# A change to a kernel

A Trainium2 kernel in raw Bass. Each change is traced through the code before it is run; then its result is given, and at the end why.

## The inputs

From the reference program:

~~~python
kernel_name = 'mk_adaln_attn_ffn_d2_seqx_r8_a56a9b'
~~~

The reference program's inputs, by name, type and shape:

~~~text
x: float32 [4, 256, 128]
cond_512: float32 [4, 64]
itok_BxS_0_999: int32 [4, 256]
itok_BxS_0_4: int32 [4, 256]
cond_64: float32 [4, 64]
fside_Bx32_0: float32 [4, 32]
mask_BxS_ik0: int32 [4, 256]
L0_cond_W_dec: float32 [64, 3870]
L0_cond_b_dec: float32 [3870]
L0_cond_V: float32 [30, 128]
L0_attn_Wq: float32 [128, 128]
L0_attn_bq: float32 [128]
L0_attn_Wk: float32 [128, 128]
L0_attn_bk: float32 [128]
L0_attn_Wv: float32 [128, 128]
L0_attn_bv: float32 [128]
L0_attn_Wproj: float32 [16, 128]
L0_attn_log_bandwidth: float32 [16]
L0_cond2_pw_g: float32 [125, 128]
L0_cond2_pw_b: float32 [125, 128]
L0_cond2_cp_g: float32 [5, 128]
L0_cond2_cp_b: float32 [5, 128]
L0_cond2_tm_g: float32 [5, 128]
L0_cond2_tm_b: float32 [5, 128]
L0_cond2_ms_g: float32 [3, 128]
L0_cond2_ms_b: float32 [3, 128]
L0_cond2_mem_W1: float32 [64, 128]
L0_cond2_mem_b1: float32 [128]
L0_cond2_mem_W2: float32 [128, 128]
L0_cond2_mem_b2: float32 [128]
L0_cond2_mem_g: float32 [128]
L0_cond2_mem_be: float32 [128]
L0_cond2_noi_W1: float32 [64, 128]
L0_cond2_noi_b1: float32 [128]
L0_cond2_noi_W2: float32 [128, 128]
L0_cond2_noi_b2: float32 [128]
L0_cond2_noi_g: float32 [128]
L0_cond2_noi_be: float32 [128]
L0_cond2_res_W1: float32 [32, 128]
L0_cond2_res_b1: float32 [128]
L0_cond2_res_W2: float32 [128, 128]
L0_cond2_res_b2: float32 [128]
L0_cond2_res_g: float32 [128]
L0_cond2_res_be: float32 [128]
L0_cond2_int_W1: float32 [768, 128]
L0_cond2_int_b1: float32 [128]
L0_cond2_int_W2: float32 [128, 128]
L0_cond2_int_b2: float32 [128]
L0_cond2_int_g: float32 [128]
L0_cond2_int_be: float32 [128]
L0_cond2_aw: float32 [6]
L0_ffn_W_in: float32 [128, 512]
L0_ffn_b_in: float32 [512]
L0_ffn_W_out: float32 [512, 128]
L0_ffn_b_out: float32 [128]
L1_cond_weight: float32 [128, 128]
L1_cond_bias: float32 [128]
L1_cond_affine_w: float32 [128, 64]
L1_cond_affine_b: float32 [128]
L1_attn_Wq: float32 [128, 128]
L1_attn_bq: float32 [128]
L1_attn_Wk: float32 [128, 128]
L1_attn_bk: float32 [128]
L1_attn_Wv: float32 [128, 128]
L1_attn_bv: float32 [128]
L1_attn_Wp: float32 [128, 128]
L1_attn_bp: float32 [128]
L1_attn_lambda_q1: float32 [8, 1, 8]
L1_attn_lambda_k1: float32 [8, 1, 8]
L1_attn_lambda_q2: float32 [8, 1, 8]
L1_attn_lambda_k2: float32 [8, 1, 8]
L1_cond2_k_aff_w: float32 [128, 64]
L1_cond2_k_aff_b: float32 [128]
L1_cond2_k_w: float32 [128, 128]
L1_cond2_k_b: float32 [128]
L1_cond2_o_aff_w: float32 [128, 64]
L1_cond2_o_aff_b: float32 [128]
L1_cond2_o_w: float32 [128, 128]
L1_cond2_o_b: float32 [128]
L1_ffn_wqkv: float32 [2, 128, 1536]
L1_ffn_q_scale: float32 [2, 64]
L1_ffn_k_scale: float32 [2, 64]
L1_ffn_wo: float32 [2, 512, 128]
L1_ffn_ln_g: float32 [2, 128]
L1_ffn_ln_b: float32 [2, 128]
L1_ffn_w1: float32 [2, 128, 682]
L1_ffn_b1: float32 [2, 682]
L1_ffn_w2: float32 [2, 341, 128]
L1_ffn_b2: float32 [2, 128]
~~~

## The kernel

This version passes the check below. Parts that the changes do not touch are left out, as marked.

~~~python
from contextlib import ExitStack
import numpy as np
import concourse.bass as bass
from concourse import mybir
F32 = mybir.dt.float32
BF16 = mybir.dt.bfloat16
I32 = mybir.dt.int32
ALU = mybir.AluOpType
ACT = mybir.ActivationFunctionType
AX = mybir.AxisListType
P = 128
B, S = 4, 256
TOK = B * S
NT = TOK // P
H = 16
HD = P // H
KDEC = 30
BANK = 512
DEPTH = 2
LH, LD = 8, 64
WIN = 64
FF = 512
HID = P * 4 * 2 // 3
GT = (HID + P - 1) // P
# ... lines 25 to 28 left out
PACKS = [
# ... lines 30 to 35 left out
    + [("st_b1", 3), ("st_b2", 3), ("st_g", 3), ("st_be", 3)]
    + [("pw", 2 * P), ("cp", 2 * P), ("tm", 2 * P), ("ms", 2 * P), ("iota", 1)]
# ... lines 38 to 44 stand in the diff
     ] * DEPTH + [[("cosq", S), ("sinq", S), ("cosk", S), ("sink", S), ("pair", 2)]]
ROPE = len(PACKS) - 1
LAYER0 = ROPE - DEPTH
def pack_columns():
    at, widths = {}, []
# ... lines 50 to 53 left out
            c += width
        widths.append(c)
# ... lines 56 to 62 stand in the diff
            "prepared_pe": ("st_hidden", "st_out", "st_mean", "st_var", "int_bias_product", "win_q_product",
                            "style_product", "demod_product"),
            "prepared_act": ("bw_exp", "bw_ln", "w6_exp", "st_exp", "st_ln", "st_rstd", "lam_exp"),
# ... lines 66 to 71 stand in the diff
        def sem(name):
            name = place[name][0] if name in place else name
            if name not in sems:
                sems[name] = ctx.enter_context(nc.semaphore(name))
            return sems[name]
        def prepared(step):
            return sem(step), place[step][1]
        def sb(name, shape, dt=F32):
            return ctx.enter_context(nc.sbuf_tensor(name, shape, dt))
        arena = sb("arena", [P, ARENA])
        def at(first, count, rows=P):
            return arena[0:rows, first:first + count]
        wt = [at(12 * TOK, WIDTHS[0])] + [sb(f"pack{n}_sb", [P, WIDTHS[n]]) for n in range(1, len(PACKS))]
        def w(name, layer=None, rows=P):
            if layer is not None:
                n = LAYER0 + layer
            else:
                n = next(n for n in range(len(PACKS)) if (n, name) in COLS)
            c, width = COLS[n, name]
            return wt[n][0:rows, c:c + width]
        ps = ctx.enter_context(nc.psum_tensor("ps", [P, 8 * BANK], F32))
        def banks(first, count=2):
            return ps[:, first * BANK:(first + count) * BANK]
        halves = [slice(0, BANK), slice(BANK, TOK)]
        tile = [slice(t * P, (t + 1) * P) for t in range(NT)]
        bat = [slice(b * S, (b + 1) * S) for b in range(B)]
        x1T = sb("x1T", [P, TOK])
        x2T = sb("x2T", [P, TOK])
        x3T = sb("x3T", [P, TOK])
        fT = x1T
        idt = w("ident")
        meanm = w("mean")
# ... lines 104 to 110 stand in the diff
            return sm[0:rows, used[0] - n:used[0]]
        def rep(ap, shape):
            return ap.to_broadcast(shape)
        mm = nc.tensor.matmul
        links = [0]
        def chained(dve):
            def link(ins):
                links[0] += 1
                ins.then_inc(sem("dve_chain"), 1)
                dve.wait_ge(sem("dve_chain"), links[0])
# ... lines 121 to 133 left out
            pe.wait_ge(sem("u_ready"), 2)
# ... lines 135 to 149 left out
                              ALU.add).then_inc(sem("u_ready"), 1)
        def act_decode(act):
            act.wait_ge(sem("u_ready"), 2)
# ... lines 153 to 161 left out
        sel_bf = sb("sel_bf", [96, H], BF16)
        qT, kT = at(2 * TOK, TOK), at(3 * TOK, TOK)
        v_tok = at(4 * TOK, TOK)
        z_all, z_rest = at(5 * TOK, TOK, 96), at(6 * TOK, TOK, 96)
# ... lines 166 to 169 left out
        z_parts = sb("z_parts", [96, TOK], BF16)
# ... lines 171 to 174 left out
        BY_ACT = 6
# ... lines 176 to 179 left out
        def pe_bump(pe, before):
            for n in range(2):
                pe.wait_ge(sem("h_ready"), n + 1)
                if n == 0:
                    pe.wait_ge(sem("u_ready"), 2)
# ... lines 185 to 187 left out
                mm(banks(2)[:, halves[n]], w("wk"), hT[:, halves[n]], start=True, stop=True).then_inc(sem("k_product"), 1)
# ... lines 189 to 201 left out
            for t in range(NT):
                nc.tensor.transpose(banks(2, 1)[:, t * H:(t + 1) * H], zk_raw[:, tile[t]],
                                    idt[0:H, 0:H]).then_inc(sem("zk_product"), 1)
# ... lines 205 to 211 stand in the diff
                if h >= 2:
                    pe.wait_ge(sem("bump_act"), BY_ACT * (h - 1))
                    pe.wait_ge(sem("bump_dve"), (8 - BY_ACT) * (h - 1))
                one_head = rep(sel_bf[:, h:h + 1], [96, P])
# ... lines 216 to 219 left out
            def average(h):
                pe.wait_ge(sem("bump_ready"), h + 1)
                if h == 0:
                    pe.wait_ge(sem("demod_ln"), 3)
                    pe.wait_ge(*prepared("int_bias"))
# ... lines 225 to 245 left out
        def act_bump_main(act, before):
# ... lines 247 to 252 left out
            for h in range(H):
# ... lines 254 to 258 left out
                for b, jt in CHUNKS[:BY_ACT]:
                    act.activation(bump[h % 2][:, (2 * b + jt) * S:(2 * b + jt + 1) * S],
                                   zq_of(h, b), ACT.Abs,
                                   bias=zk_neg[:, (2 * b + jt) * H + h:(2 * b + jt) * H + h + 1]
                                   ).then_inc(sem("bump_act"), 1)
        def dve_bump(dve):
# ... lines 265 to 274 left out
            dve.wait_ge(*prepared("bw_ln"))
            link(dve.tensor_tensor(bw_tmp[2], bw_tmp[2], bw_tmp[0], ALU.add))
            link(dve.reciprocal(inv_bw, bw_tmp[2]))
        def dve_bump_main(dve, before):
# ... lines 279 to 284 left out
            dve.tensor_tensor(v_tok.rearrange("p (t c) -> p t c", t=NT),
                              banks(6).rearrange("p (t c) -> p t c", t=NT),
                              rep(w("bv").unsqueeze(1), [P, NT, P]), ALU.add).then_inc(sem("v_ready"), 1)
            for x in range(2):
                dve.wait_ge(sem("z_product"), x + 1)
                dve.tensor_copy(z_pair[:, x * P:(x + 1) * P], banks(x, 1)[:, 0:P]).then_inc(sem("z_pair_ready"), 1)
# ... lines 291 to 305 stand in the diff
                              rep(inv_bw[:, 1:1 + H].unsqueeze(1), [P, NT, H]), ALU.mult).then_inc(sem("zk_ready"), 1)
# ... lines 307 to 309 left out
            for h in range(H):
# ... lines 311 to 315 left out
                for b, jt in CHUNKS[BY_ACT:]:
                    dve.tensor_scalar(bump[h % 2][:, (2 * b + jt) * S:(2 * b + jt + 1) * S],
                                      zq_of(h, b),
                                      zk[:, (2 * b + jt) * H + h:(2 * b + jt) * H + h + 1], None,
                                      ALU.subtract).then_inc(sem("bump_dve"), 1)
                dve.wait_ge(sem("bump_dve"), (8 - BY_ACT) * (h + 1))
                part = bump[h % 2][:, BY_ACT * S:8 * S].bitcast(I32)
# ... lines 323 to 329 left out
            dve.tensor_tensor(x1T[:], banks(0), x_in, ALU.add).then_inc(sem("x1_ready"), 1)
# ... lines 331 to 337 left out
        def act_norm(act, u):
            for n in range(2):
                act.wait_ge(sem("ln_centred"), 2 * u + n + 1)
                act.activation(ln_s[:, halves[n]], ln_c[:, halves[n]], ACT.Square).then_inc(sem("ln_square"), 1)
            for n in range(2):
                act.wait_ge(sem("ln_var"), 2 * u + n + 1)
                act.activation(ln_n[:, halves[n]], banks(2)[:, halves[n]], ACT.Ln, bias=eps_ln).then_inc(sem("ln_log"), 1)
                act.wait_ge(sem("ln_log"), 2 * u + n + 1)
                act.activation(ln_s[:, halves[n]], ln_n[:, halves[n]], ACT.Exp, scale=-0.5).then_inc(sem("ln_rstd"), 1)
        def dve_norm(dve, u, src, dst, name):
            for n in range(2):
                dve.wait_ge(sem("ln_mean"), 2 * u + n + 1)
                dve.tensor_tensor(ln_c[:, halves[n]], src[:, halves[n]], banks(0)[:, halves[n]],
                                  ALU.subtract).then_inc(sem("ln_centred"), 1)
            for n in range(2):
                dve.wait_ge(sem("ln_rstd"), 2 * u + n + 1)
                dve.wait_ge(sem("ln_centred"), 2 * u + n + 1)
# ... lines 355 to 357 left out
        ids_i = at(8 * TOK, 3 * TOK).bitcast(I32)
# ... lines 359 to 365 stand in the diff
        int_w = at(19 * TOK, 6 * P)
        int_mnr = at(20 * TOK, P)
        int_bias = small(B)
# ... lines 369 to 372 left out
        def pe_states(pe):
# ... lines 374 to 380 left out
            pe.wait_ge(*prepared("st_act"))
# ... lines 382 to 404 left out
        def dve_states(dve):
# ... lines 406 to 438 left out
            dve.wait_ge(*prepared("int_bias_product"))
# ... lines 440 to 446 left out
        def pe_adaln(pe):
            def gather(i):
# ... lines 449 to 451 left out
                for part in range(2):
                    for n in range(2):
                        last = mm(banks(4 + 2 * part)[:, halves[n]], w(name, rows=rows)[:, part * P:(part + 1) * P],
# ... lines 455 to 461 stand in the diff
            gather(1)
# ... lines 463 to 466 left out
            pe.wait_ge(sem("ln_centred"), 4)
            parts = [(int_mnr, x1T, None), (int_w[:, P:2 * P], tn, "t_norm_ready"),
                     (int_w[:, 5 * P:6 * P], sn, "s_norm_ready"), (int_w[:, 0:P], h2, "h2_ready")]
            for i, (wi, src, ready) in enumerate(parts):
                if ready:
                    pe.wait_ge(sem(ready), 1)
                for n in range(2):
                    last = mm(banks(0)[:, halves[n]], wi, src[:, halves[n]], start=(i == 0), stop=(i == 3),
                              skip_group_check=True)
            last.then_inc(sem("int_product"), 1)
# ... lines 477 to 483 left out
        def act_adaln(act):
            act_norm(act, 0)
            act_norm(act, 1)
            act.wait_ge(sem("int_product"), 1)
            act.wait_ge(*prepared("int_bias"))
            for b in range(B):
                act.activation(zmid[:, bat[b]], banks(0)[:, bat[b]], ACT.Silu,
                               bias=int_bias[:, b:b + 1]).then_inc(sem("int_act"), 1)
            for n in range(2):
                act.wait_ge(sem("int_product2"), n + 1)
                act.activation(z2[:, halves[n]], banks(2)[:, halves[n]], ACT.Identity,
                               bias=w("int_b2")).then_inc(sem("z2_ready"), 1)
            act_norm(act, 2)
        def dve_adaln(dve):
# ... lines 498 to 510 left out
            dve_norm(dve, 2, z2, cT, "c_norm")
            dve.wait_ge(sem("c_norm"), 2)
            dve.tensor_scalar(cT, cT, w("int_g"), w("int_be"), ALU.mult, ALU.add).then_inc(sem("c_ready"), 1)
# ... lines 514 to 520 stand in the diff
        amax = small(1 + NF)
        amax_one, amax_row = small(1, 1), small(1, 1)
        q_scale = [small(3), small(3)]
# ... lines 524 to 527 left out
        def dve_quantise_weights(dve):
            link = chained(dve)
            wi, wo = (w(k).rearrange("p (f c) -> p f c", f=NF) for k in ("win_T", "wout"))
            dve.tensor_copy(ident_bf[:], idt).then_inc(sem("ident_bf_ready"), 1)
# ... lines 532 to 544 left out
                last = dve.tensor_scalar(wout_sim[:, tile[f]], w("wout")[:, tile[f]], wout_scale[:, f:f + 1],
                                         ROUND, ALU.mult, ALU.add)
# ... lines 547 to 622 left out
                                     ALU.add).then_inc(sem("x2_ready"), 1)
# ... lines 624 to 637 left out
            last.then_inc(sem("demod_product"), 1)
        def act_modulation(act):
            act.wait_ge(*prepared("demod_product"))
            for i in range(3):
                act.activation(demod_ln[i], banks(6, 1)[:, 16 + i * B:16 + (i + 1) * B], ACT.Ln,
                               bias=eps_mod).then_inc(sem("demod_ln"), 1)
# ... lines 644 to 667 left out
        def dve_modulated(dve, i, first, dst, name):
            for b in range(B):
# ... lines 670 to 763 stand in the diff
            for n in range(2):
# ... lines 765 to 782 stand in the diff
        def dve_lambda(dve):
# ... lines 784 to 786 left out
            link(dve.tensor_reduce(lam_s, lam_p.rearrange("p (h d) -> p h d", d=HD), AX.X, ALU.add))
            dve.tensor_scalar(lam_s, lam_s, 5.0, None, ALU.min).then_inc(sem("lam_sum"), 1)
            dve.wait_ge(*prepared("lam_exp"))
# ... lines 790 to 828 stand in the diff
                                     ALU.add).then_inc(sem("cat_ready"), 1)
            dve.wait_ge(sem("diff_product"), 2)
            dve.scalar_tensor_tensor(x3T[:], banks(2), w("apb"), x2T[:], ALU.add, ALU.add).then_inc(sem("x3_ready"), 1)
# ... lines 832 to 838 left out
        g_m, g_den = small(NT * H), small(NT * H)
        g_av = [at((9 + i) * TOK, TOK) for i in range(4)]
# ... lines 841 to 849 stand in the diff
            for d in range(H):
# ... lines 851 to 857 left out
        def act_token(act):
            act.wait_ge(sem("kx_T"), 1)
            src = banks(2).rearrange("p (t h c) -> p t h c", t=NT, h=H)
            act.activation(kxv[:, :, 0:H, :], src, ACT.Copy).then_inc(sem("kx_ready"), 1)
            act.activation(kxv[:, :, H:HX, :], src[:, :, 0:H - 1, :], ACT.Copy).then_inc(sem("kx_ready"), 1)
            act.wait_ge(sem("g_scores"), HALF + 1)
# ... lines 864 to 870 stand in the diff
        def pool_token(pool):
            pool.wait_ge(sem("kx_ready"), 2)
            for d in range(HALF + 1):
                if d >= 2:
# ... lines 875 to 881 stand in the diff
            if d >= 4:
# ... lines 883 to 886 left out
        def dve_token(dve):
# ... lines 888 to 899 left out
            dve.tensor_tensor(s3, s3, rep(g_m.unsqueeze(2), [P, NT * H, H]), ALU.subtract).then_inc(sem("g_shifted"), 1)
            dve.wait_ge(sem("g_exp"), 1)
# ... lines 902 to 908 stand in the diff
            dve.wait_ge(sem("o_product"), 1)
            dve_modulated(dve, 2, 0, fT, "f_ready")
# ... lines 911 to 939 left out
        def dve_shift(dve, dst, src, name):
            first, rest, _ = shifted(dst)
# ... lines 942 to 954 left out
                    last = mm(banks(6, 1)[:, t * H + 2 * j:t * H + 2 * j + 2], l_sq[j % 2][:, tile[t]], w("pair"),
                              start=True, stop=True)
# ... lines 957 to 996 left out
            def scores(u):
                t, hg = LUNITS[u]
                if u >= 2:
                    pe.wait_ge(sem("l_probs_ready"), lu + u - 1)
                n = KEYS if t % 2 else P
                k0 = (t + 1) * P - n
                for i in range(4):
                    j, half = 2 * hg + i // 2, i % 2
                    o = (2 * (u % 2) + half) * BANK + (i // 2) * KEYS
                    mm(ps[:, o:o + n], qkT[j][64 * half:64 * half + 64, tile[t]],
                       qkT[4 + j][64 * half:64 * half + 64, k0:k0 + n], start=True, stop=False,
                       tile_position=(64 * half, 0), skip_group_check=True)
                    last = mm(ps[:, o:o + n], ident_bf[:], tri_sb[:, KEYS - n:KEYS], start=False, stop=True,
                              skip_group_check=True)
                last.then_inc(sem("l_scores"), 1)
            def turn(u):
                pe.wait_ge(sem("l_probs_ready"), lu + u + 1)
                if lu + u >= 1:
                    pe.wait_ge(sem("l_probsT_ready"), 2 * (lu + u))
                for i in range(4):
                    for c in range(2):
                        last = nc.tensor.transpose(banks(4)[:, (2 * i + c) * P:(2 * i + c + 1) * P],
                                                   l_probs[u % 2][:, (2 * i + c) * P:(2 * i + c + 1) * P], idt)
                last.then_inc(sem("l_turned"), 1)
            def values(u):
                t, hg = LUNITS[u]
                pe.wait_ge(sem("l_probsT_ready"), 2 * (lu + u) + 2)
                if lu + u >= 2:
                    pe.wait_ge(sem("lo_ready"), lu + u - 1)
                for i in range(4):
                    o = (6 + u % 2) * BANK + i * LD
                    h = 4 * hg + i
                    pt = l_probsT[u % 2]
                    if t % 2:
                        mm(ps[:, o:o + LD], pt[:, 2 * i * P:(2 * i + 1) * P],
                           v_l[:, (t - 1) * FF + h * LD:(t - 1) * FF + (h + 1) * LD], start=True, stop=False)
                    last = mm(ps[:, o:o + LD], pt[:, (2 * i + 1) * P:(2 * i + 2) * P],
                              v_l[:, t * FF + h * LD:t * FF + (h + 1) * LD], start=(t % 2 == 0), stop=True)
                last.then_inc(sem("l_values"), 1)
# ... lines 1036 to 1082 left out
        def act_local(act, l):
# ... lines 1084 to 1089 left out
            for t in range(NT):
                act.wait_ge(sem("v_l_product"), NT * l + t + 1)
                act.activation(v_l[:, t * FF:(t + 1) * FF], banks(7 if t % 2 == 0 else 0, 1),
                               ACT.Copy).then_inc(sem("v_l_ready"), 1)
            act.wait_ge(sem("ss_ready"), l + 1)
            act.activation(rn, ss, ACT.Sqrt).then_inc(sem("norm_root"), 1)
# ... lines 1096 to 1102 stand in the diff
                if u < 2:
                    pass
                for i in range(4):
                    o = (2 * (u % 2) + i % 2) * BANK + (i // 2) * KEYS
                    h = 4 * hg + i
                    last = act.activation(l_probs[u % 2][:, (2 * i + 2) * P - n:(2 * i + 2) * P], ps[:, o:o + n], ACT.Exp,
                                          bias=l_bias[u % 2][:, i:i + 1], scale=rq8[:, t * LH + h:t * LH + h + 1],
# ... lines 1110 to 1112 left out
                act.activation(l_probsT[u % 2][:, 0:BANK], banks(4, 1), ACT.Copy).then_inc(sem("l_probsT_ready"), 1)
            for j in range(1, 4, 2):
                act.wait_ge(sem("lo_T"), 4 * l + j + 1)
                act.wait_ge(sem("loT_ready"), 4 * l + j)
                act.activation(loT[j], banks(2 * (j % 2)), ACT.Copy).then_inc(sem("loT_ready"), 1)
            act_norm(act, 3 + l)
            for i in range(GT):
# ... lines 1120 to 1122 left out
                act.activation(gate[i % 2], banks(4 * (i % 2) + 2), ACT.Gelu,
                               bias=w("b1", l)[:, GT + i:GT + i + 1]).then_inc(sem("gate_ready"), 1)
# ... lines 1125 to 1129 left out
        def dve_local(dve, l):
            link = chained(dve)
# ... lines 1132 to 1138 stand in the diff
            dve.wait_ge(sem("rope_ready"), 4 * l + 4)
            for j in range(8):
                cos, sin = (rep(rope[l][:, i * S:(i + 1) * S].unsqueeze(1), [P, B, S]) for i in ((0, 1) if j < 4 else (2, 3)))
# ... lines 1142 to 1152 left out
            dve.reciprocal(rn, rn).then_inc(sem("rn_ready"), 1)
# ... lines 1154 to 1217 left out
        def sync_scores(sp):
# ... lines 1219 to 1221 left out
            sp.wait_ge(sem("z_stored"), 16)
            sp.wait_ge(sem("z_cleared"), 1)
# ... lines 1224 to 1232 left out
        def _(sp):
            for n in range(len(PACKS)):
                sp.dma_start(wt[n][:, :], packs[n]).then_inc(sem(f"load{n}"), 16)
                if n == 2:
                    for i, a in enumerate(ids):
                        sp.dma_start(ids_i[:, i * TOK:(i + 1) * TOK], a.partition_broadcast(P)).then_inc(sem("load_ids"), 16)
# ... lines 1239 to 1244 stand in the diff
        @block.gpsimd
        def _(pool):
            pool.memset(zq_raw, 0.0).then_inc(sem("z_cleared"), 1)
# ... lines 1248 to 1254 stand in the diff
        @block.tensor
# ... lines 1256 to 1287 left out
def tables():
    half = np.arange(0, LD, 2, dtype=np.float32)
# ... lines 1290 to 1294 left out
    scale = np.concatenate([base[None, :].astype(np.float64) ** power[:, None]] * 2, axis=1)
# ... lines 1296 to 1298 left out
    return {k: np.tile(v.T, (2, 1)).astype(np.float32) for k, v in got.items()}
def kernel(**inputs):
    import concourse.bacc as bacc
    from concourse.bass_utils import run_bass_kernel_spmd
    a = {k: np.asarray(v) for k, v in inputs.items()}
    def col(v):
# ... lines 1305 to 1314 stand in the diff
        out[:v.shape[0]] = v
        return out.reshape(n, P, -1).transpose(1, 0, 2).reshape(P, -1)
# ... lines 1317 to 1328 left out
    for part in range(3):
        logbw[32 * part:32 * part + H, 0] = a["L0_attn_log_bandwidth"]
        sel[32 * part:32 * part + H] = np.eye(H)
# ... lines 1332 to 1339 stand in the diff
        "wq": a["L0_attn_Wq"].T, "wk": a["L0_attn_Wk"].T, "wv": a["L0_attn_Wv"].T,
        "bq": col(a["L0_attn_bq"]), "bk": col(a["L0_attn_bk"]), "bv": row(a["L0_attn_bv"]),
        "wproj": wproj, "same_head": np.repeat(np.eye(H, dtype=np.float32), HD, axis=0), "logbw": logbw, "sel": sel,
        "ident": np.eye(P, dtype=np.float32), "mean": np.full((P, P), 1.0 / P, np.float32), "small": small,
        "ones_row": np.ones((1, P), np.float32),
        "cond64": a["cond_64"].T, "fside": a["fside_Bx32_0"].T, "aw": row(cond2["aw"]),
        "iota": col(np.arange(P, dtype=np.float32)),
# ... lines 1347 to 1354 stand in the diff
        "mc_b": col(a["L1_cond_bias"]),
        "pair": np.repeat(np.eye(2, dtype=np.float32), LD, axis=0),
# ... lines 1357 to 1359 left out
        for k, src, turn in (("wT", "w", 1), ("affT", "aff_w", 1), ("affb", "aff_b", 0), ("b", "b", 0)):
# ... lines 1361 to 1370 left out
    for l in range(DEPTH):
        f = {k[len("L1_ffn_"):]: v[l] for k, v in a.items() if k.startswith("L1_ffn_")}
        layers.append({
# ... lines 1374 to 1376 left out
            "qs": np.tile(col(f["q_scale"]), (2, 1)), "ks": np.tile(col(f["k_scale"]), (2, 1)),
            "qsr": np.tile(col(f["q_scale"]), (2, 1)), "ksr": np.tile(col(f["k_scale"]), (2, 1)),
# ... lines 1379 to 1391 left out
    for k, name in (("ids_pw", "itok_BxS_0_999"), ("ids_tm", "itok_BxS_0_4"), ("ids_ms", "mask_BxS_ik0")):
        arrays[k] = a[name].reshape(TOK)
    nc = bacc.Bacc("TRN2", target_bir_lowering=False, num_devices=1)
    aps = {k: nc.dram_tensor(k, v.shape, mybir.dt.from_np(v.dtype), kind="ExternalInput").ap()
# ... lines 1396 to 1401 stand in the diff
~~~

## The check

Each version is built for the chip and then run in the instruction-level simulator with its race detector on. The run must end, and the outputs must be finite and agree with the reference within bounds. A version can fail by a data race, a semaphore race, a deadlock, NaN or inf, wrong values, a read of memory that it has not written, or a refusal by the build. The simulator fills memory that was never written with NaN and refuses most reads of bytes that still belong to an earlier tile.

## Change 1, to the kernel above

~~~diff
--- before.py
+++ after.py
@@ -38,7 +38,7 @@
     + [("int_W1", 6 * P), ("int_W2", P), ("int_b1", 1), ("int_b2", 1), ("int_g", 1), ("int_be", 1)]
     + [("win_T", FF), ("b_in", FF // P), ("wout", FF), ("b_out", 1)],
     [(f"m{n}_{k}", c) for n in "cko" for k, c in (("wT", P), ("affT", P), ("affb", 1), ("b", 1))]
-    + [("aq", 4 * P), ("ak", 4 * P), ("aqb", 4), ("akb", 4), ("av", P), ("avb", P), ("ap", P), ("apb", 1),
+    + [("aq", P), ("ak", P), ("aqb", 1), ("akb", 1), ("av", P), ("avb", P), ("ap", P), ("apb", 1),
        ("lam", 4 * 64)],
 ] + [[("qkv", 12 * P), ("qrot", 4 * P), ("krot", 4 * P), ("wo", 4 * P), ("w1", 2 * GT * P), ("b1", 2 * GT),
       ("w2", GT * P), ("b2", 1), ("qs", 1), ("ks", 1), ("qsr", 1), ("ksr", 1), ("lng", 1), ("lnb", 1)]
@@ -56,7 +56,7 @@
     return at, widths
 COLS, WIDTHS = pack_columns()
 ARENA = 23 * TOK
-def build_program(nc, packs, ids, tri, z_dram, out):
+def build_program(nc, packs, ids, tri, z_dram, qk_dram, out):
     ctx = ExitStack()
     with ctx:
         PREPARATIONS = {
@@ -66,6 +66,9 @@
             "prepared_dve": ("bw_abs", "sel_ready", "bw_one", "w6_shift", "st_x", "int_w_ready", "st_act", "st_y",
                              "st_sq", "st_ready", "int_bias", "ident_bf_ready", "win_q_ready", "wout_ready",
                              "win_qT_ready", "style2_ready", "lam_sum"),
+            "passed_dve": ("x1_ready", "x2_ready", "y_raw", "y_ready", "av_ready", "max_wide_ready",
+                           "m_parts_ready", "cat_ready", "x3_ready", "kxT_ready", "g_shifted", "g_weights",
+                           "f_ready"),
         }
         place = {step: (group, n + 1) for group, steps in PREPARATIONS.items() for n, step in enumerate(steps)}
         sems = {}
@@ -104,7 +107,7 @@
         eps_ln, eps_mod, one_col = w("small")[:, 0:1], w("small")[:, 1:2], w("small")[:, 2:3]
         tri_sb = sb("tri_sb", [P, KEYS], BF16)
         ident_bf = sb("ident_bf", [P, P], BF16)
-        sm = sb("sm", [P, 1540])
+        sm = sb("sm", [P, 1800])
         used = [0]
         def small(n, rows=P):
             used[0] += n
@@ -205,7 +208,7 @@
             before(pe)
             def spread(h):
                 if h == 0:
-                    pe.wait_ge(sem("z_parts_ready"), 6)
+                    pe.wait_ge(sem("z_parts_ready"), 1)
                     pe.wait_ge(*prepared("sel_ready"))
                     pe.wait_ge(sem("zk_ready"), 2)
                     pe.wait_ge(sem("h_ready"), 2)
@@ -291,15 +294,8 @@
             dve.wait_ge(sem("zq_loaded"), 48)
             link(dve.tensor_scalar(z_all.rearrange("p (b h u) -> p b h u", b=B, h=H),
                                    zq_raw.rearrange("p (h b u) -> p b h u", b=B, h=H), inv_bw[0:96, 0:1], None, ALU.mult))
-            dve.tensor_copy(z_parts[:, :], z_all).then_inc(sem("z_parts_ready"), 1)
-            dve.wait_ge(sem("z_parts_ready"), 1)
-            dve.tensor_tensor(z_rest[32:64], z_all[32:64], z_parts[32:64, :], ALU.subtract)
-            link(dve.tensor_tensor(z_rest[64:96], z_all[64:96], z_parts[64:96, :], ALU.subtract))
-            dve.tensor_copy(z_parts[32:64, :], z_rest[32:64]).then_inc(sem("z_parts_ready"), 1)
+            split_parts(dve, link, z_all, z_rest)
             dve.tensor_copy(z_parts[64:96, :], z_rest[64:96]).then_inc(sem("z_parts_ready"), 1)
-            dve.wait_ge(sem("z_parts_ready"), 3)
-            link(dve.tensor_tensor(z_rest[64:96], z_rest[64:96], z_parts[64:96, :], ALU.subtract))
-            dve.tensor_copy(z_parts[64:96, :], z_rest[64:96]).then_inc(sem("z_parts_ready"), 3)
             dve.wait_ge(sem("zk_product"), NT)
             dve.tensor_tensor(zk.rearrange("p (t h) -> p t h", t=NT),
                               banks(2, 1)[:, 0:NT * H].rearrange("p (t h) -> p t h", t=NT),
@@ -359,7 +355,7 @@
         onehot = {"pw": at(16 * TOK, TOK), "tm": at(17 * TOK, TOK), "cp": at(17 * TOK, TOK), "ms": at(18 * TOK, TOK)}
         xn, h1, tn, sn, h2 = (at((3 + i) * TOK, TOK) for i in range(5))
         hn = at(8 * TOK, TOK)
-        zmid, z2, cT = at(9 * TOK, TOK), at(10 * TOK, TOK), at(11 * TOK, TOK)
+        zmid, z2, cT = at(9 * TOK, TOK), at(10 * TOK, TOK), at(22 * TOK, TOK)
         w6, w6_tmp = small(6), [small(6), small(6), small(1), small(1), small(1)]
         st_x, st_e, st_y = small(12), small(12), small(12)
         st_c, st_q, st_m = small(12), small(12), small(12)
@@ -455,7 +451,7 @@
                                   onehot[name][0:rows, halves[n]], start=True, stop=True)
                 last.then_inc(sem("gathered"), 1)
             pe.wait_ge(sem("onehots"), 3)
-            pe.wait_ge(sem("x1_ready"), 1)
+            pe.wait_ge(*prepared("x1_ready"))
             pe_norm(pe, 0, x1T)
             pe.wait_ge(*prepared("int_bias"))
             gather(0)
@@ -514,7 +510,7 @@
             dve.wait_ge(sem("c_ready"), 1)
         NF = FF // P
         win_r, win_max, win_scale, win_inv = at(21 * TOK, FF), small(NF), small(NF), small(NF)
-        wout_sim, wout_max, wout_scale = at(22 * TOK, FF), small(NF), small(NF)
+        wout_sim, wout_max, wout_scale = w("wout"), small(NF), small(NF)
         win_q = sb("win_q", [P, FF], BF16)
         win_qT = sb("win_qT", [P, FF], BF16)
         c_hi, c_lo = sb("c_hi", [P, TOK], BF16), sb("c_lo", [P, TOK], BF16)
@@ -670,94 +666,112 @@
                 last = dve.tensor_scalar(dst[:, bat[b]], banks(first)[:, bat[b]], demod[i][:, b:b + 1],
                                          w(f"m{MODS[i]}_b"), ALU.mult, ALU.add)
             last.then_inc(sem(name), 1)
-        yT = at(16 * TOK, TOK)
-        q_sp, k_sp = at(0, 4 * TOK), at(4 * TOK, 4 * TOK)
-        neg_max = at(12 * TOK, 4 * TOK)
-        v9 = at(19 * TOK, NT * H * (HD + 1))
-        v9v = v9[:, :].rearrange("p (t h c) -> p t h c", t=NT, h=H)
-        probs = [at((8 + i) * TOK, TOK) for i in range(4)]
-        o_tok, catT = at(18 * TOK, TOK), at(17 * TOK, TOK)
+        Q_PARTS, K_PARTS = (0, 0, 1, 1, 0, 2), (0, 1, 0, 1, 2, 0)
+        q_st = at(5 * TOK, 8 * TOK).bitcast(BF16)
+        k_st = at(13 * TOK, 8 * TOK).bitcast(BF16)
+        yT = at(21 * TOK, TOK)
+        qk32 = [at(0, TOK), at(TOK, TOK)]
+        qk_parts = [at(2 * TOK, 3 * TOK // 2).bitcast(BF16), at(7 * TOK // 2, 3 * TOK // 2).bitcast(BF16)]
+        probs = [at(i * TOK, TOK) for i in range(4)]
+        m_rest = at(21 * TOK, TOK, 96)
+        o_raw = [at(21 * TOK, TOK), at(22 * TOK, TOK)]
+        o_tok, catT = at(4 * TOK, TOK), at(5 * TOK, TOK)
+        v9 = wt[1][:, 0:NT * H * (HD + 1)]
+        v9v = v9.rearrange("p (t h c) -> p t h c", t=NT, h=H)
+        max_wide = wt[1][:, NT * H * (HD + 1):NT * H * (HD + 1) + NT * 96]
+        neg_max = small(NT * H)
         r_den = small(NT * H)
         lam_p, lam_s, lam_v = small(4 * HD * 4), small(2 * HD), small(2)
         def pool_clear(pool):
-            pool.wait_ge(sem("u_ready"), 2)
-            pool.memset(neg_max, 0.0).then_inc(sem("cleared"), 1)
             for n in range(2):
                 pool.memset(l_probs[n][:, :], 0.0).then_inc(sem("cleared"), 1)
-        def pool_clear_values(pool):
-            pool.wait_ge(sem("int_product"), 1)
-            pool.wait_ge(*prepared("demod_product"))
-            pool.memset(v9[:, :], 1.0).then_inc(sem("cleared"), 1)
+        def pool_clear_stacks(pool):
+            pool.wait_ge(*prepared("x1_ready"))
+            pool.memset(v9, 1.0).then_inc(sem("cleared"), 1)
+            pool.memset(max_wide, 0.0).then_inc(sem("cleared"), 1)
+            pool.wait_ge(sem("ln_centred"), 6)
+            pool.memset(q_st, 0.0).then_inc(sem("cleared"), 1)
+            pool.memset(k_st, 0.0).then_inc(sem("cleared"), 1)
         UNITS = [(b, g) for b in range(B) for g in range(4)]
         PAIRS = [(b, g, pair) for b, g in UNITS for pair in range(2)]
+        def stacked(st, h, first, count):
+            return st[:, h * TOK + first:h * TOK + first + count]
         def pe_diff(pe):
-            pe.wait_ge(sem("x2_ready"), 1)
+            pe.wait_ge(*prepared("x2_ready"))
             pe.wait_ge(sem("w_mod_ready"), 3)
             pe_modulated(pe, 0, 0, x2T, "y_product")
-            pe.wait_ge(sem("y_ready"), 1)
-            for g in range(4):
-                for i, (name, ready) in enumerate((("aq", "aq_ready"), ("ak", "ak_ready"))):
-                    if g:
-                        pe.wait_ge(sem(ready), g)
-                    for n in range(2):
-                        last = mm(banks(2 * i)[:, halves[n]], w(name)[:, tile[g]], yT[:, halves[n]], start=True, stop=True)
-                    last.then_inc(sem("aqk_product"), 1)
+            pe.wait_ge(*prepared("y_ready"))
+            for i, name in enumerate(("aq", "ak")):
+                for n in range(2):
+                    last = mm(banks(2 * i)[:, halves[n]], w(name), yT[:, halves[n]], start=True, stop=True)
+                last.then_inc(sem("aqk_product"), 1)
             for t in range(NT):
                 last = mm(banks(4)[:, tile[t]], yT[:, tile[t]], w("av"), start=True, stop=True)
             last.then_inc(sem("av_product"), 1)
-            pe.wait_ge(sem("av_ready"), 1)
-            pe.wait_ge(sem("aq_ready"), 4)
-            pe.wait_ge(sem("ak_ready"), 4)
+            pe.wait_ge(*prepared("av_ready"))
+            pe.wait_ge(sem("qk_split"), 6)
             for u, (b, g) in enumerate(UNITS):
+                if b % 2 == 0 and g == 0:
+                    pe.wait_ge(sem(f"stacked{b // 2}"), 16 * 12)
                 if u >= 2:
                     pe.wait_ge(sem("neg_max"), u - 1)
-                for qt in range(2):
-                    for r in range(4):
+                for r in range(4):
+                    for qt in range(2):
                         c = (4 * (u % 2) + r) * BANK + qt * S
-                        last = mm(ps[:, c:c + S], q_sp[32 * r:32 * r + HD, g * TOK + b * S + qt * P:g * TOK + b * S + (qt + 1) * P],
-                                  k_sp[32 * r:32 * r + HD, g * TOK + b * S:g * TOK + (b + 1) * S], start=True, stop=True,
-                                  tile_position=(32 * r, 0))
+                        last = mm(ps[:, c:c + S], stacked(q_st, 4 * g + r, b * S + qt * P, P),
+                                  stacked(k_st, 4 * g + r, b * S, S), start=True, stop=True)
                 last.then_inc(sem("scores"), 1)
-            pe.wait_ge(sem("neg_max"), 16)
-            for g in range(4):
-                for t in range(NT):
-                    last = nc.tensor.transpose(banks(2 * g)[:, tile[t]], neg_max[:, (g * NT + t) * P:(g * NT + t + 1) * P], idt)
-                last.then_inc(sem("max_T"), 1)
+            pe.wait_ge(*prepared("max_wide_ready"))
+            for t in range(NT):
+                last = nc.tensor.transpose(banks(0)[0:96, tile[t]], max_wide[:, t * 96:(t + 1) * 96], idt)
+            last.then_inc(sem("max_T"), 1)
             def scores(u):
                 b, g, pair = PAIRS[u]
-                if u >= 3:
-                    pe.wait_ge(sem("probs_ready"), u - 2)
-                for kt in range(2):
-                    for x in range(2):
-                        r = 2 * pair + x
-                        c = (2 * (u % 3) + x) * BANK + kt * S
-                        last = mm(ps[:, c:c + S],
-                                  k_sp[32 * r:32 * r + HD + 1, g * TOK + b * S + kt * P:g * TOK + b * S + (kt + 1) * P],
-                                  q_sp[32 * r:32 * r + HD + 1, g * TOK + b * S:g * TOK + (b + 1) * S],
-                                  start=True, stop=True, tile_position=(32 * r, 0))
-                last.then_inc(sem("scores_T"), 1)
-            def values(u):
-                b, g, pair = PAIRS[u]
-                pe.wait_ge(sem("probs_ready"), u + 1)
-                if u % 8 == 0 and b >= 2:
-                    pe.wait_ge(sem("o_tok_ready"), b - 1)
+                if u >= 2:
+                    pe.wait_ge(sem("probs_ready"), u - 1)
                 for x in range(2):
                     h = 4 * g + 2 * pair + x
-                    for it in range(2):
-                        c = (6 + b % 2) * BANK + (it * H + h) * (HD + 1)
-                        for kt in range(2):
-                            last = mm(ps[:, c:c + HD + 1],
-                                      probs[u % 4][:, (2 * x + kt) * S + it * P:(2 * x + kt) * S + (it + 1) * P],
-                                      v9v[:, 2 * b + kt, h, :], start=(kt == 0), stop=(kt == 1))
+                    bank = banks(2 * (u % 2) + x, 1)
+                    for kt in range(2):
+                        mm(bank[:, kt * S:(kt + 1) * S], stacked(k_st, h, b * S + kt * P, P), stacked(q_st, h, b * S, S),
+                           start=(kt == 0), stop=False, skip_group_check=True)
+                    last = mm(bank.rearrange("p (k q) -> p k q", k=2), rep(sel_bf[:, h:h + 1], [96, P]),
+                              rep(z_parts[:, bat[b]].unsqueeze(1), [96, 2, S]), start=False, stop=True,
+                              skip_group_check=True)
+                last.then_inc(sem("scores_T"), 1)
+            def values(n):
+                b, g = UNITS[n]
+                pe.wait_ge(sem("probs_ready"), 2 * n + 2)
+                if n >= 2:
+                    pe.wait_ge(sem("o_raw_ready"), n - 1)
+                for kt in range(2):
+                    for r in range(4):
+                        last = mm(ps[32 * r:32 * r + HD + 1, (4 + n % 2) * BANK:(4 + n % 2) * BANK + S],
+                                  v9v[:, 2 * b + kt, 4 * g + r, :],
+                                  probs[(2 * n + r // 2) % 4][:, (2 * (r % 2) + kt) * S:(2 * (r % 2) + kt + 1) * S],
+                                  start=(kt == 0), stop=(kt == 1))
                 last.then_inc(sem("probs_used"), 1)
-            pe.wait_ge(sem("q_shifted"), 4)
+            def turn(b):
+                pe.wait_ge(sem("o_raw_ready"), 4 * b + 4)
+                if b:
+                    pe.wait_ge(sem("o_tok_ready"), b)
+                for it in range(2):
+                    for g in range(4):
+                        last = nc.tensor.transpose(banks(6)[:, (4 * it + g) * P:(4 * it + g + 1) * P],
+                                                   o_raw[b % 2][:, g * S + it * P:g * S + (it + 1) * P], idt)
+                last.then_inc(sem("o_turned"), 1)
+            pe.wait_ge(*prepared("m_parts_ready"))
             scores(0)
             scores(1)
-            for u in range(len(PAIRS)):
-                if u + 2 < len(PAIRS):
-                    scores(u + 2)
-                values(u)
-            pe.wait_ge(sem("cat_ready"), 1)
+            for n in range(16):
+                values(n)
+                if n < 15:
+                    scores(2 * n + 2)
+                    scores(2 * n + 3)
+                if n % 4 == 0 and n:
+                    turn(n // 4 - 1)
+            turn(3)
+            pe.wait_ge(*prepared("cat_ready"))
             for t in range(NT):
                 last = nc.tensor.transpose(banks(0)[:, tile[t]], o_tok[:, tile[t]], idt)
             last.then_inc(sem("cat_T"), 1)
@@ -765,18 +779,33 @@
                 pe.wait_ge(sem("catT_ready"), n + 1)
                 mm(banks(2)[:, halves[n]], w("ap"), catT[:, halves[n]], start=True, stop=True).then_inc(sem("diff_product"), 1)
         def act_diff(act):
-            for g in range(4):
-                act.wait_ge(sem("aqk_product"), 2 * g + 1)
-                act.activation(q_sp[:, g * TOK:(g + 1) * TOK], banks(0), ACT.Identity,
-                               bias=w("aqb")[:, g:g + 1]).then_inc(sem("aq_ready"), 1)
+            for i, bias in enumerate(("aqb", "akb")):
+                act.wait_ge(sem("aqk_product"), i + 1)
+                act.activation(qk32[i], banks(2 * i), ACT.Identity, bias=w(bias)).then_inc(sem("qk32_ready"), 1)
+                act.activation(qk_parts[i][:, 0:TOK], banks(2 * i), ACT.Identity, bias=w(bias)).then_inc(sem("qk_high"), 1)
+            for i in range(2):
+                act.wait_ge(sem("qk_rest"), i + 1)
+                act.activation(qk_parts[i][:, TOK:2 * TOK], qk32[i], ACT.Copy).then_inc(sem("qk_mid"), 1)
             for u in range(len(PAIRS)):
                 act.wait_ge(sem("scores_T"), u + 1)
                 if u >= 4:
-                    act.wait_ge(sem("probs_used"), u - 3)
-                act.activation(probs[u % 4], banks(2 * (u % 3)), ACT.Exp, scale=HD ** -0.5).then_inc(sem("probs_ready"), 1)
+                    act.wait_ge(sem("probs_used"), u // 2 - 1)
+                act.activation(probs[u % 4], banks(2 * (u % 2)), ACT.Exp, scale=HD ** -0.5).then_inc(sem("probs_ready"), 1)
             act.wait_ge(sem("cat_T"), 1)
             for n in range(2):
                 act.activation(catT[:, halves[n]], banks(0)[:, halves[n]], ACT.Copy).then_inc(sem("catT_ready"), 1)
+        def sync_stack(sp):
+            for i in range(2):
+                sp.wait_ge(sem("qk_split"), 3 * i + 3)
+                sp.dma_start(qk_dram[i], qk_parts[i]).then_inc(sem("qk_stored"), 16)
+            sp.wait_ge(sem("qk_stored"), 32)
+            sp.wait_ge(sem("cleared"), 6)
+            for half in range(2):
+                for i, (st, parts) in enumerate(((q_st, Q_PARTS), (k_st, K_PARTS))):
+                    src = qk_dram[i].rearrange("(h d) (n t) -> n d h t", d=HD, n=3)
+                    for row, part in enumerate(parts):
+                        sp.dma_start(st[row * HD:(row + 1) * HD].rearrange("p (h t) -> p h t", h=H)[:, :, halves[half]],
+                                     src[part][:, :, halves[half]]).then_inc(sem(f"stacked{half}"), 16)
         def act_lambda(act):
             act.wait_ge(*prepared("lam_sum"))
             act.activation(lam_p[:, 0:16], lam_s, ACT.Exp).then_inc(sem("lam_exp"), 1)
@@ -790,39 +819,65 @@
             link(dve.tensor_tensor(lam_s[:, 0:8], lam_p[:, 8:16], lam_p[:, 0:8], ALU.subtract))
             link(dve.tensor_reduce(lam_v[:, 0:1], lam_s[:, 0:8], AX.X, ALU.add))
             link(dve.tensor_scalar(lam_v[:, 1:2], lam_v[:, 0:1], 0.125, -0.8, ALU.mult, ALU.add))
+        def split_parts(dve, link, src, rest):
+            link(dve.tensor_copy(z_parts[:, :], src))
+            dve.tensor_tensor(rest[32:64], src[32:64], z_parts[32:64, :], ALU.subtract)
+            link(dve.tensor_tensor(rest[64:96], src[64:96], z_parts[64:96, :], ALU.subtract))
+            dve.tensor_copy(z_parts[32:64, :], rest[32:64])
+            link(dve.tensor_copy(z_parts[64:96, :], rest[64:96]))
+            link(dve.tensor_tensor(rest[64:96], rest[64:96], z_parts[64:96, :], ALU.subtract))
+        def diff_output(dve, link, b):
+            dve.wait_ge(sem("o_turned"), b + 1)
+            acc = banks(6).rearrange("p (n c) -> p n c", c=32)
+            rd = r_den[:, 2 * b * H:2 * (b + 1) * H]
+            link(dve.reciprocal(rd, acc[:, :, HD]))
+            dve.tensor_tensor(o_tok[:, bat[b]].rearrange("p (h c) -> p h c", c=HD), acc[:, :, 0:HD],
+                              rep(rd.unsqueeze(2), [P, 2 * H, HD]), ALU.mult).then_inc(sem("o_tok_ready"), 1)
         def dve_diff(dve):
             link = chained(dve)
             dve.wait_ge(sem("y_product"), 1)
             dve.wait_ge(sem("demod_ready"), 3)
             dve_modulated(dve, 0, 0, yT, "y_raw")
-            dve.wait_ge(sem("y_raw"), 1)
+            dve.wait_ge(*prepared("y_raw"))
             dve.tensor_scalar(yT, yT, 256.0, -256.0, ALU.min, ALU.max).then_inc(sem("y_ready"), 1)
-            for g in range(4):
-                dve.wait_ge(sem("aqk_product"), 2 * g + 2)
-                dve.tensor_scalar(k_sp[:, g * TOK:(g + 1) * TOK], banks(2), w("akb")[:, g:g + 1], None,
-                                  ALU.add).then_inc(sem("ak_ready"), 1)
+            for i in range(2):
+                dve.wait_ge(sem("qk32_ready"), i + 1)
+                dve.wait_ge(sem("qk_high"), i + 1)
+                dve.tensor_tensor(qk32[i], qk32[i], qk_parts[i][:, 0:TOK], ALU.subtract).then_inc(sem("qk_rest"), 1)
+            for i in range(2):
+                dve.wait_ge(sem("qk_mid"), i + 1)
+                dve.wait_ge(sem("qk_rest"), i + 1)
+                dve.tensor_tensor(qk_parts[i][:, 2 * TOK:3 * TOK], qk32[i], qk_parts[i][:, TOK:2 * TOK],
+                                  ALU.subtract).then_inc(sem("qk_split"), 3)
             dve.wait_ge(sem("av_product"), 1)
-            dve.wait_ge(sem("cleared"), 4)
+            dve.wait_ge(sem("cleared"), 6)
             dve.tensor_tensor(v9v[:, :, :, 0:HD], banks(4).rearrange("p (t h c) -> p t h c", t=NT, h=H),
                               rep(w("avb").rearrange("p (h c) -> p h c", h=H).unsqueeze(1), [P, NT, H, HD]),
                               ALU.add).then_inc(sem("av_ready"), 1)
-            nm = neg_max.rearrange("p (g t r c) -> p g t r c", g=4, t=NT, r=4)
+            nm = neg_max.rearrange("p (t h) -> p h t", t=NT)
             for u, (b, g) in enumerate(UNITS):
                 dve.wait_ge(sem("scores"), u + 1)
-                dve.tensor_reduce(nm[:, g, 2 * b:2 * b + 2, :, HD].rearrange("p q r -> p r q"),
+                dve.tensor_reduce(nm[:, 4 * g:4 * g + 4, 2 * b:2 * b + 2],
                                   banks(4 * (u % 2), 4).rearrange("p (r q k) -> p r q k", r=4, q=2),
                                   AX.X, ALU.max, negate=True).then_inc(sem("neg_max"), 1)
-            for g in range(4):
-                dve.wait_ge(sem("max_T"), g + 1)
-                dve.tensor_tensor(q_sp[:, g * TOK:(g + 1) * TOK], q_sp[:, g * TOK:(g + 1) * TOK], banks(2 * g),
-                                  ALU.add).then_inc(sem("q_shifted"), 1)
-            for b in range(B):
-                dve.wait_ge(sem("probs_used"), 8 * (b + 1))
-                acc = banks(6 + b % 2, 1)[:, 0:2 * H * (HD + 1)].rearrange("p (h c) -> p h c", c=HD + 1)
-                rd = r_den[:, 2 * b * H:2 * (b + 1) * H]
-                link(dve.reciprocal(rd, acc[:, :, HD]))
-                dve.tensor_tensor(o_tok[:, bat[b]].rearrange("p (h c) -> p h c", c=HD), acc[:, :, 0:HD],
-                                  rep(rd.unsqueeze(2), [P, 2 * H, HD]), ALU.mult).then_inc(sem("o_tok_ready"), 1)
+            dve.wait_ge(sem("neg_max"), 16)
+            dve.tensor_copy(max_wide.rearrange("p (t n c) -> p t n c", t=NT, n=3)[:, :, :, 0:H],
+                            rep(neg_max.rearrange("p (t h) -> p t h", t=NT).unsqueeze(2),
+                                [P, NT, 3, H])).then_inc(sem("max_wide_ready"), 1)
+            dve.memset(ps[:, 4 * BANK:4 * BANK + S], 0.0)
+            dve.memset(ps[:, 5 * BANK:5 * BANK + S], 0.0)
+            dve.wait_ge(sem("max_T"), 1)
+            split_parts(dve, link, banks(0)[0:96, :], m_rest)
+            dve.tensor_copy(z_parts[64:96, :], m_rest[64:96]).then_inc(sem("m_parts_ready"), 1)
+            for n, (b, g) in enumerate(UNITS):
+                dve.wait_ge(sem("probs_used"), n + 1)
+                if g == 0 and b >= 2:
+                    dve.wait_ge(sem("o_turned"), b - 1)
+                dve.tensor_copy(o_raw[b % 2][:, g * S:(g + 1) * S],
+                                ps[:, (4 + n % 2) * BANK:(4 + n % 2) * BANK + S]).then_inc(sem("o_raw_ready"), 1)
+                if g == 0 and b:
+                    diff_output(dve, link, b - 1)
+            diff_output(dve, link, B - 1)
             dve.wait_ge(sem("o_tok_ready"), B)
             ov = o_tok.rearrange("p (t x c) -> p t x c", t=NT, x=2)
             dve.scalar_tensor_tensor(ov[:, :, 0, :], ov[:, :, 1, :], lam_v[:, 1:2], ov[:, :, 0, :], ALU.mult,
@@ -841,9 +896,9 @@
         g_oT = at(19 * TOK, TOK)
         HALF = H // 2
         def pe_token(pe):
-            pe.wait_ge(sem("x3_ready"), 1)
+            pe.wait_ge(*prepared("x3_ready"))
             pe_modulated(pe, 1, 0, x3T, "kx_product")
-            pe.wait_ge(sem("kxT_ready"), 1)
+            pe.wait_ge(*prepared("kxT_ready"))
             for t in range(NT):
                 last = nc.tensor.transpose(banks(2)[:, tile[t]], kxT[:, tile[t]], idt)
             last.then_inc(sem("kx_T"), 1)
@@ -864,7 +919,7 @@
             for d in range(HALF + 1, H):
                 act.activation(g_sv[:, :, 0:H - d, d], g_sv[:, :, d:H, H - d], ACT.Copy).then_inc(sem("g_mirror"), 1)
                 act.activation(g_sv[:, :, H - d:H, d], g_sv[:, :, 0:d, H - d], ACT.Copy).then_inc(sem("g_mirror"), 1)
-            act.wait_ge(sem("g_shifted"), 1)
+            act.wait_ge(*prepared("g_shifted"))
             act.activation(g_e, g_s, ACT.Exp, scale=HD ** -0.5).then_inc(sem("g_exp"), 1)
             act.wait_ge(sem("g_av_used"), H)
             act.activation(g_oT, banks(4), ACT.Copy).then_inc(sem("g_oT_ready"), 1)
@@ -875,7 +930,7 @@
                     pool.wait_ge(sem("g_scores"), d - 1)
                 pool.tensor_tensor(g_prod[d % 2].rearrange("p (t h c) -> p t h c", t=NT, h=H), kxv[:, :, 0:H, :],
                                    kxv[:, :, d:d + H, :], ALU.mult).then_inc(sem("g_product"), 1)
-            pool.wait_ge(sem("g_weights"), 1)
+            pool.wait_ge(*prepared("g_weights"))
             for d in range(2, H, 3):
                 token_values(pool, d, "g_av_pool")
         def token_values(eng, d, name):
@@ -902,7 +957,7 @@
             link(dve.tensor_reduce(g_m, e3, AX.X, ALU.add))
             link(dve.reciprocal(g_den, g_m))
             dve.tensor_tensor(e3, e3, rep(g_den.unsqueeze(2), [P, NT * H, H]), ALU.mult).then_inc(sem("g_weights"), 1)
-            dve.wait_ge(sem("g_weights"), 1)
+            dve.wait_ge(*prepared("g_weights"))
             for d in range(H):
                 if d % 3 != 2:
                     token_values(dve, d, "g_av_dve")
@@ -1096,7 +1151,7 @@
             for u, (t, hg) in enumerate(LUNITS):
                 n = KEYS if t % 2 else P
                 act.wait_ge(sem("l_bias_ready"), lu + u + 1)
-                act.wait_ge(sem("cleared"), 3)
+                act.wait_ge(sem("cleared"), 2)
                 if lu + u >= 2:
                     act.wait_ge(sem("l_turned"), lu + u - 1)
                     act.wait_ge(sem("lo_ready"), lu + u - 1)
@@ -1132,7 +1187,7 @@
             lu, l8 = l * NU, 8 * l
             src = fT
             if l == 0:
-                dve.wait_ge(sem("f_ready"), 1)
+                dve.wait_ge(*prepared("f_ready"))
             else:
                 dve.wait_ge(sem("f_out"), 1)
             dve_shift(dve, hs, src, "hs_ready")
@@ -1239,6 +1294,7 @@
                     sp.dma_start(tri_sb[:, :], tri).then_inc(sem("load_mask"), 16)
                 if n == 4:
                     sync_scores(sp)
+            sync_stack(sp)
             sp.wait_ge(sem("out_ready"), 1)
             sp.dma_start(out, x3T[:, :]).then_inc(sem("stored"), 16)
             sp.wait_ge(sem("stored"), 16)
@@ -1248,7 +1304,7 @@
             pool_onehots(pool)
             pool_clear(pool)
             pool_rope(pool)
-            pool_clear_values(pool)
+            pool_clear_stacks(pool)
             pool_token(pool)
             for l in range(DEPTH):
                 pool_local(pool, l)
@@ -1305,10 +1361,6 @@
         return v.reshape(-1, 1)
     def row(v):
         return np.tile(v.reshape(1, -1), (P, 1))
-    def spread_heads(v):
-        out = np.zeros(v.shape[:-1] + (4, 4, 32), np.float32)
-        out[..., 0:HD] = v.reshape(v.shape[:-1] + (4, 4, HD))
-        return out.reshape(v.shape[:-1] + (4 * P,))
     def by_tile(v):
         n = -(-v.shape[0] // P)
         out = np.zeros((n * P, v.shape[1]), np.float32)
@@ -1332,8 +1384,6 @@
     small = np.zeros((P, 8), np.float32)
     small[:, 0], small[:, 1], small[:, 2:] = 1e-5, 1e-8, 1.0
     cond2 = {k[len("L0_cond2_"):]: v for k, v in a.items() if k.startswith("L0_cond2_")}
-    akb = spread_heads(a["L1_attn_bk"]).reshape(4, P).T.copy()
-    akb[HD::32] = 1.0
     named = {
         "cond": a["cond_512"].T, "cond512": a["cond_512"].T, "wdec": wdec.transpose(0, 2, 1).reshape(64, -1), "bdec": bdec[:P],
         "bdec_last": col(bdec[P]), "x": a["x"].reshape(TOK, P).T, "vdec": a["L0_cond_V"],
@@ -1347,8 +1397,7 @@
         "int_W1": by_tile(cond2["int_W1"]), "int_W2": cond2["int_W2"],
         "win_T": by_tile(a["L0_ffn_W_in"].T), "b_in": by_tile(col(a["L0_ffn_b_in"])),
         "wout": by_tile(a["L0_ffn_W_out"]), "b_out": col(a["L0_ffn_b_out"]),
-        "aq": spread_heads(a["L1_attn_Wq"].T), "ak": spread_heads(a["L1_attn_Wk"].T),
-        "aqb": spread_heads(a["L1_attn_bq"]).reshape(4, P).T, "akb": akb,
+        "aq": a["L1_attn_Wq"].T, "ak": a["L1_attn_Wk"].T, "aqb": col(a["L1_attn_bq"]), "akb": col(a["L1_attn_bk"]),
         "av": a["L1_attn_Wv"].T, "avb": row(a["L1_attn_bv"]), "ap": a["L1_attn_Wp"].T, "apb": col(a["L1_attn_bp"]),
         "lam": row(np.concatenate([a[f"L1_attn_lambda_{k}"].reshape(-1) for k in ("q1", "k1", "q2", "k2")])),
         "mc_wT": a["L1_cond_weight"].T, "mc_affT": a["L1_cond_affine_w"].T, "mc_affb": col(a["L1_cond_affine_b"]),
@@ -1396,6 +1445,7 @@
            for k, v in arrays.items()}
     out = nc.dram_tensor("out", (P, TOK), F32, kind="ExternalOutput").ap()
     build_program(nc, [aps[f"pack{n}"] for n in range(len(PACKS))], [aps[k] for k in ("ids_pw", "ids_tm", "ids_ms")],
-                  aps["mask"], nc.dram_tensor("z_scratch", (2 * P, P), F32, kind="Internal").ap(), out)
+                  aps["mask"], nc.dram_tensor("z_scratch", (2 * P, P), F32, kind="Internal").ap(),
+                  nc.dram_tensor("qk_scratch", (2, P, 3 * TOK), BF16, kind="Internal").ap(), out)
     got = run_bass_kernel_spmd(nc, [arrays], core_ids=[0]).results[0]["out"]
     return np.ascontiguousarray(got.T).reshape(B, S, P)
~~~

### Trace

**Step 1. Inventory, in diff order.**
- PACKS: `aq`, `ak` shrink from 4*P to P columns, and their biases from 4 to 1.
- `build_program` gains `qk_dram`. Group `passed_dve` puts 13 DVE steps on one semaphore.
- `sm` grows from 1540 to 1800.
- `z_parts_ready` goes from 6 to 1, and the split becomes `split_parts`.
- `cT` moves to 22*TOK. `wout_sim` becomes `w("wout")`, in place.
- Attention rewrite: `q_st` takes arena 5..13 TOK, `k_st` 13..21, `yT` 21, `qk32` 0..2, `qk_parts` 2..5, `probs` 0..4, `m_rest` 21, `o_raw` 21 and 22, `o_tok` 4, `catT` 5. `v9` and `max_wide` take `wt[1]` columns 0..1920.
- New semaphores: `qk32_ready`, `qk_high`, `qk_rest`, `qk_mid`, `qk_split`, `qk_stored`, `stacked0/1`, `o_raw_ready`, `o_turned`.
- `pool_clear_stacks`, `sync_stack`, `cleared` thresholds, waits renamed to `prepared(...)`, host arrays.

**Step 2. The merged counter.** Can a wait be met by another step's increment? `sem(name)` maps every listed name to `passed_dve`, and `prepared` gives the ordinal. DVE order is x1 (1), x2 (2), y_raw (3), y_ready (4), av_ready (5), max_wide (6), m_parts (7), cat (8), x3 (9), then the token steps, and `dve_diff` emits its steps in that order. VectorE's queue is strict FIFO per the Trainium skill's PSUM page, and each step was formerly awaited at 1. Printed waits are all converted; unseen ones cannot be judged.

**Step 3. `split_parts` in the first attention.** The high copy is linked. Two subtractions follow, the second linked; two copies, the second linked; the last subtraction is linked; then one increment by the caller. Rows 0..32 hold high, 32..64 middle, 64..96 low, as before. PE waits for 1, given by the last copy. The function is defined further down, but is called only when a block runs.

**Step 4. Space.** Packs lose 2*(384+3) = 774 columns. `sm` gains 260, of which `neg_max` takes 128. `cT` and `o_raw[1]` end at 23*TOK, which is `ARENA`. No overflow.

**Step 5. `cleared`.** Increments are two `l_probs`, `v9`, `max_wide`, `q_st`, `k_st`: six, all from Pool. ACT waits for 2; DVE and SP for 6. The removed `u_ready` wait guarded `neg_max` over pack 0, and that memset is gone.

**Step 6. Do the early stack clears hit live bytes?** `ln_centred` 6 means DVE has centred both halves of `z2`. By then `int_product` has read `tn`, `sn`, `h2`, `int_w`; `zmid` was read before `z2`; one-hots were gathered earlier. `cT`, still to be written, was moved out of 5..21 to 22, and `wout_sim`, which held 22, moved away. FFN scratch on left-out lines cannot be checked. Printed `win_r` at 21 is outside both stacks.

**Step 7. `wt[1]` as scratch.** 8*16*9 = 1152, plus 8*96 = 768, is 1920 columns. Pool waits for x1. Contents of that pack, `ident` among the possibilities, are on left-out lines; this stays open.

**Step 8. Splitting q and k.** ACT writes `qk32[i]` and the bf16 high part from banks 2i. DVE waits for both and subtracts in place. ACT waits `qk_rest` and writes the middle; DVE waits `qk_mid` and writes the low part, adding 3. SP waits 3, then 6. PE's wait for 6 also covers ACT's PSUM reads. Banks 4 and 5 are covered by `av_ready`.

**Step 9. DMA.** `qk_parts[i]` is [128, 3072] bf16, matching `qk_dram[i]`. The source view `n d h t` at a part is [8,16,1024]; halved, [8,16,512], like the destination. Destination partitions come only from dim 0. SP waits `qk_stored` 32 before reading back, which is the full total of both stores. Each half gets 2*6 = 12 loads; PE waits 192. Unfilled rows 48..127 were zeroed. The six part pairs cover all products down to high*low.

**Step 10. Score maxima.** Unit u uses banks 4*(u%2)+r; u=2 waits `neg_max` 1, u=15 waits 14. The reduction output [4,2] matches `p h t`. The copy fills 16 of every 32 columns of the cleared `max_wide`. Transposes give [96,128] in banks 0 and 1. Zero rows match zero rows of `sel_bf`.

**Step 11. Transposed scores.** In each bank, kt=0 starts and clears the bank's bits; kt=1 with start=False finds clear bits and overwrites; the third matmul adds -max to all 512 columns. N is 512, one bank. u=2 waits `probs_ready` 1, freeing banks 0 and 1. `scores(0)` follows `m_parts_ready`, hence the DVE reads of bank 0. ACT at u=4 waits `probs_used` 1, at u=31 waits 14; both match the unit that last used that slot.

**Step 12. Values.** Four heads write partitions 32r..32r+8 of bank 4 or 5. Each start clears only its own quadrant, so kt=1 accumulates properly. Rows 9..31 of each quadrant were set by the two DVE memsets, issued after `neg_max` 16, so `o_raw` copies finite data; untouched partitions keep their data. Is partition 96 legal without `tile_position`? The Trainium skill's TensorE page allows output starts 0/32/64/96; how the builder derives a default is not shown.

**Step 13. Turns and deadlock.** n=4: PE issues `values(4)`, `scores(10)`, `scores(11)`, then `turn(0)` waiting `o_raw_ready` 4. DVE has copied n=3, meets `probs_used` 5, copies n=4, then waits `o_turned` 1. ACT for u=9 needs `probs_used` 3, met. `turn(1)` needs `o_raw_ready` 8 and `o_tok_ready` 1, both given before. DVE at n=8 waits `o_turned` 1 before overwriting `o_raw[0]`. `turn(3)` needs 16 and 3, met at n=15 and n=12. No cycle. Column (4it+g)*128+32r+c reads as n = 16*it+h, matching `o_tok`.

**Step 14. Overlays.** `probs` replace `qk32`/`qk_parts` after scores, so after the stores. `m_rest` replaces `yT` after `av_product`. `catT` over `q_st` follows `cat_T`, after all scores. `o_tok` over `qk_parts[1]` also comes after the stores.

**Step 15. In-place `wout`.** The printed operation reads and writes the same 128 columns exactly, an ordinary in-place use.

**Step 16. Weighing.** No printed line fails. The riskiest access is the zeroing and reuse of memory: `wt[1]` and the stacks. The stacks are closed for the printed buffers by `pool.wait_ge(sem("ln_centred"), 6)` together with the moved `cT`; the contents of `wt[1]` remain unseen. Second is the output at partition 96. The forecast is a pass, with residual doubt about a race or overwritten constants.

Verdict before the run: it passes the check (chance of passing: 64 in 100).

### Result

The version passed the check.

## Why change 1 passed

A near version failed with a semaphore race:

~~~text
SemaphoreRace: PE (I-833) waits for semaphore $118 stacked >= 192, which can be met by SP (I-81) (incremented it to 16), SP (I-82) (incremented it to 32), SP (I-83) (incremented it to 48), SP (I-84) (incremented it to 64), SP (I-85) (incremented it to 80), SP (I-86) (incremented it to 96), SP (I-87) (incremented it to 112), SP (I-88) (incremented it to 128), SP (I-89) (incremented it to 144), SP (I-90) (incremented it to 160), SP (I-91) (incremented it to 176), SP (I-92) (incremented it to 192) and also by SP (I-87) (incremented it to 112), SP (I-88) (incremented it to 128), SP (I-89) (incremented it to 144), SP (I-90) (incremented it to 160), SP (I-91) (incremented it to 176), SP (I-92) (in [cut]
~~~

From that version to this one:

~~~diff
--- before.py
+++ after.py
@@ -713,5 +713,5 @@
             for u, (b, g) in enumerate(UNITS):
                 if b % 2 == 0 and g == 0:
-                    pe.wait_ge(sem("stacked"), 16 * 12 * (b // 2 + 1))
+                    pe.wait_ge(sem(f"stacked{b // 2}"), 16 * 12)
                 if u >= 2:
                     pe.wait_ge(sem("neg_max"), u - 1)
@@ -806,5 +806,5 @@
                     for row, part in enumerate(parts):
                         sp.dma_start(st[row * HD:(row + 1) * HD].rearrange("p (h t) -> p h t", h=H)[:, :, halves[half]],
-                                     src[part][:, :, halves[half]]).then_inc(sem("stacked"), 16)
+                                     src[part][:, :, halves[half]]).then_inc(sem(f"stacked{half}"), 16)
         def act_lambda(act):
             act.wait_ge(*prepared("lam_sum"))
~~~

The weakest place is PE's wait for the restacked operands. SP issues 24 loads with no wait between them, 12 per half, and each adds 16. Half 0 fills token columns 0 to 511 (batches 0 and 1), half 1 the rest.

The line that keeps this right is `.then_inc(sem(f"stacked{half}"), 16)`, paired with `pe.wait_ge(sem(f"stacked{b // 2}"), 16 * 12)`. Each semaphore receives exactly 12 * 16 = 192, so 192 means that every load of that half has landed.

The near version counted both halves on `stacked`, which reaches 384. Its message names the PE wait `>= 192`, met by SP I-81 to I-92 "and also by" another set beginning I-87 to I-92. The rest is cut; likely that set is completed by loads of the second half.

The rule comes from the message and the Trainium skill's DMA page: completion is not FIFO, and DMAs in flight on one semaphore can fill each other's count. A partial threshold over loads in flight together therefore names no particular loads. On a chip, PE could read rows of `q_st` or `k_st` that are still zero (not run).

The wait on `qk_stored` at 32 is sound for the same reason: two stores of 16 are its whole total.

The trace in hindsight. The forecast was right. Step 9 decides it: it counts 12 loads per half against PE's 192 and calls 32 the full total of both stores. It does not say that one shared semaphore would have broken the wait, and step 16 ranks zeroing, memory reuse and the partition-96 output as riskiest instead. Step 2's "each step was formerly awaited at 1" is too wide: `max_wide_ready` and `m_parts_ready` are new in this change.

Steps 2, 6 and 7 rested partly on left-out lines: unseen waits, FFN scratch and the contents of `wt[1]`. In this run the pass settles these, and the build accepted the output at partition 96 that step 12 left open. It settles none of them for the chip.

To carry over. When a change issues several DMAs on one queue and a consumer waits for only part of them, check that the wait equals the whole count its semaphore can receive by then, that every increment it does not count is ordered after the wait or after the increments it counts, or that each part has its own semaphore.
